# A change to a kernel

A Trainium2 kernel in raw Bass. Each change is traced through the code before it is run; then its result is given, and at the end why.

## The inputs

From the reference program:

~~~python
kernel_name = 'mk_gnn_resnorm_d4_gnn_r32_f0b73e'
~~~

The reference program's inputs, by name, type and shape:

~~~text
x: float32 [3125, 128]
src: int32 [100000]
dst: int32 [100000]
edge_attr_32: float32 [100000, 32]
edge_type_9: int32 [100000]
edge_weight: float32 [100000]
L0_gnn_W1: float32 [128, 128]
L0_gnn_b1: float32 [128]
L0_gnn_W2: float32 [128, 128]
L0_gnn_b2: float32 [128]
L1_gnn_Wq: float32 [128, 128]
L1_gnn_bq: float32 [128]
L1_gnn_Wk: float32 [128, 128]
L1_gnn_bk: float32 [128]
L1_gnn_Wv: float32 [128, 128]
L1_gnn_bv: float32 [128]
L1_gnn_We: float32 [32, 128]
L1_gnn_Wskip: float32 [128, 128]
L1_gnn_bskip: float32 [128]
L1_gnn_W1: float32 [128, 128]
L1_gnn_b1: float32 [128]
L1_gnn_W2: float32 [128, 128]
L1_gnn_b2: float32 [128]
L3_gnn_weights: float32 [3, 18, 128, 128]
L3_gnn_biases: float32 [3, 18, 128]
~~~

## The kernel

This version passes the check below. Parts that the changes do not touch are left out, as marked.

~~~python
from contextlib import ExitStack
import numpy as np
import concourse.bass as bass
from concourse import mybir
ALU = mybir.AluOpType
ACT = mybir.ActivationFunctionType
F32 = mybir.dt.float32
I32 = mybir.dt.int32
U16 = mybir.dt.uint16
BF16 = mybir.dt.bfloat16
AX = mybir.AxisListType
P = 128
D = 128
N = 3125
E = 100000
BLOCKS = -(-N // P)
ROWS = BLOCKS * P
TILES = -(-E // P)
EDGES = TILES * P
PAD_NODE = ROWS - 1
CHUNK = 5
# ... lines 22 to 24 left out
GROUP = 8
SLOTS = 64
RING = SLOTS // GROUP
ROUNDS = -(-PAIRS // (2 * GROUP))
PAIRS_PAD = ROUNDS * 2 * GROUP
PAIR_BLOCKS = -(-PAIRS_PAD // P)
PAIR_COLS = PAIR_BLOCKS * P
HEADS = 4
# ... lines 33 to 35 left out
RELATIONS = 9
RW = 2 * RELATIONS * D
HW = RELATIONS * D
PIECE = 3 * D
PIECES = HW // PIECE
REC = 4
NODES = 5
WINDOWS = ROWS // NODES
CHUNK_W = 4
REGIONS = 4
# ... lines 46 to 48 left out
W_WAYS = 4
W_GROUPS = -(-(TILES + WINDOWS - 1) // GROUP)
W_PAIRS = W_GROUPS * GROUP
W_BLOCKS = -(-W_PAIRS // P)
W_COLS = W_BLOCKS * P
SPLIT_BLOCKS = -(-SPLITS // P)
SCAT = 17
SCAT_ROUNDS = TILES // (2 * SCAT)
BIG = 1.0e30
# ... lines 58 to 63 stand in the diff
    spent = []
    def __init__(self, nc, stack):
        self.nc, self.stack = nc, stack
    @classmethod
    def clear(cls, nc):
# ... lines 69 to 71 left out
    def sb(self, name, shape, dt=F32):
        return self.stack.enter_context(self.nc.sbuf_tensor(name, shape, dt))
    def sem(self, name):
        s = self.nc.alloc_semaphore(name)
        Memory.spent.append(s)
        return s
class Chain:
    def __init__(self, eng, sem, start=0):
        self.eng, self.sem, self.start, self.n = eng, sem, start, 0
    def __call__(self, ins):
        self.n += 1
        ins.then_inc(self.sem, 1)
        self.eng.wait_ge(self.sem, self.start + self.n)
def pairs_of(ps, half, width):
    return [ps[:, (half * GROUP // 2 + j // 2) * BANK + (j % 2) * (BANK // 2):][:, 0:width] for j in range(GROUP)]
def load_and_record(nc, S, dram, w):
    with ExitStack() as stack:
        m = Memory(nc, stack)
        raw = {k: m.sb("raw_" + k, [P, TILES], I32) for k in ("src", "dst", "next", "type")}
# ... lines 91 to 95 left out
        filled, loaded, placed = m.sem("filled"), m.sem("loaded"), m.sem("placed")
        consts, packed, counted, summed, flagged = (m.sem(n) for n in (
# ... lines 98 to 100 left out
        listed, located = m.sem("listed"), m.sem("located")
        full = E // TILES
        rest = E - full * TILES
        even = full - full % 16
# ... lines 105 to 108 left out
        def _(pool):
# ... lines 110 to 113 left out
            pool.affine_select(out=S["ident"][:, :], in_=S["ident"][:, :], compare_op=ALU.is_equal, fill=0.0,
                               base=0, pattern=[[-1, P]], channel_multiplier=1).then_inc(placed, 1)
            pool.affine_select(out=S["strict"][:, :], in_=S["strict"][:, :], compare_op=ALU.is_gt, fill=0.0,
                               base=0, pattern=[[1, P]], channel_multiplier=-1).then_inc(placed, 1)
            pool.iota(S["col"][:, :], pattern=[[1, P]], base=0, channel_multiplier=0,
                      allow_small_or_imprecise_dtypes=True).then_inc(placed, 1)
            pool.iota(S["part"][:, :], pattern=[[0, 1]], base=0, channel_multiplier=1,
                      allow_small_or_imprecise_dtypes=True).then_inc(placed, 1)
            pool.wait_ge(placed, 4)
        def edge_list(eng, tile, a, start, done):
# ... lines 124 to 126 left out
            eng.dma_start(tile[full:full + 1, 0:rest - start], a[start + full * TILES:E].rearrange("(p c) -> p c", p=1)).then_inc(done, 16)
# ... lines 128 to 189 left out
            link(dve.tensor_tensor(falls[:, :], raw["dst"][:, :], raw["next"][:, :], ALU.is_gt))
# ... lines 191 to 207 left out
def sort_by_key(nc, S, name, field, keys, shift):
    with ExitStack() as stack:
# ... lines 210 to 215 left out
        at = m.sb(name + "_at", [P, TILES])
# ... lines 217 to 219 left out
        first = m.sb(name + "_first", [P, 1])
        ranked, prefixed, order, again = (m.sem(name + n) for n in ("_ranked", "_prefixed", "_order", "_again"))
        rv = S["rec"][:, :].rearrange("p (c r) -> p c r", r=REC)
        STEPS = 5
# ... lines 224 to 257 left out
def scatter_records(nc, S, name, target, attr_from=None, attr_to=None):
    with ExitStack() as stack:
        m = Memory(nc, stack)
        place = m.sb(name + "_place", [P, 2 * SCAT], I32)
        carry = m.sb(name + "_carry", [P, 2 * SCAT * REC])
        feats = m.sb(name + "_feats", [P, 2 * SCAT * EDGE_DIM]) if attr_from is not None else None
        copied = [m.sem(f"{name}_copied{h}") for h in range(2)]
        sent = [m.sem(f"{name}_sent{h}") for h in range(2)]
        fetched = [m.sem(f"{name}_fetched{h}") for h in range(2)]
        aside = m.sem(name + "_aside")
# ... lines 268 to 324 left out
RECORD_PARTS = {"index": 6, "link": 302, "l0": 70, "m0": 30, "project": 22, "maxima": 82, "weigh": 100, "m1": 42, "l2": 76, "norm": 0}
RECORD_PARTS["norm"] = TILES - sum(RECORD_PARTS.values())
def part_of(stage):
    names = list(RECORD_PARTS)
    first = sum(RECORD_PARTS[n] for n in names[:names.index(stage)])
    return first, first + RECORD_PARTS[stage]
class Stair:
    def __init__(self, m, S, name, per, pair_blocks, outputs, stored=False):
        self.name, self.per, self.blocks, self.outputs, self.stored = name, per, pair_blocks, outputs, stored
# ... lines 334 to 336 left out
        self.rows = m.sb(name + "_rows", [P, pair_blocks, P * REC])
# ... lines 338 to 344 left out
        self.count = m.sb(name + "_count", [P, pair_blocks + SPLIT_BLOCKS])
# ... lines 346 to 354 left out
        self.turned_columns = m.sb(name + "_rowsteps", [self.steps_of, P], I32)
def index_stage(nc, S, dram, tag, node_field, records, specs, send=None):
    with ExitStack() as stack:
# ... lines 358 to 360 left out
        wide = m.sb(tag + "_wide", [P, 2, widest])
        below = m.sb(tag + "_below", [P, TILES])
        ready, spread, tiled, stepped, flipped, listed = (m.sem(tag + n) for n in (
            "_iota", "_spread", "_tiled", "_stepped", "_flipped", "_listed"))
        got = [m.sem(f"{tag}_got{k}") for k in range(len(stairs))]
        order, built, turned, kept, filed, saved = (m.sem(tag + n) for n in (
# ... lines 367 to 411 left out
        def _(dve):
            link = Chain(dve, order)
            def climb_of(s, k):
# ... lines 415 to 430 left out
                steps, held_i, count = s.columns, s.held_i, s.count
# ... lines 432 to 513 left out
def sort_by_block(nc, S, dram):
    DIGITS = ((0, 12, 4096.0), (32, 6, 64.0), (64, 0, 1.0))
    ROWS3 = 96
    PIECES = [(lo, min(lo + BANK, TILES)) for lo in range(0, TILES, BANK)]
    with ExitStack() as stack:
# ... lines 519 to 529 left out
        first = m.sb("sb_first", [ROWS3, 1])
        before = m.sb("sb_before", [ROWS3, 1])
        base_i = m.sb("sb_basei", [ROWS3, TILES], I32)
        digits = m.sb("sb_digits", [ROWS3, TILES], BF16)
        place = m.sb("sb_place", [P, TILES])
# ... lines 535 to 625 left out
def send_records(pool, S, dram, stage):
    first, last = part_of(stage)
# ... lines 628 to 630 left out
def link_nodes(nc, S, dram):
    WHOLE, REST = divmod(W_GROUPS, W_WAYS)
    MAIN = KEYS // 16 * 16
    with ExitStack() as stack:
# ... lines 635 to 643 left out
        evicted, saved = ([m.sem(f"ln_{n}{r}") for r in range(REGIONS)] for n in ("evicted", "saved"))
# ... lines 645 to 647 left out
        def _(pool):
            tiles = dram["attr"].rearrange("(t e) d -> t (e d)", e=P)
            first, last = part_of("link")
# ... lines 651 to 683 left out
        def _(pe):
            pe.wait_ge(blank, 2)
            pe.sem_inc(paired, W_WAYS)
            def group(i, q):
                start = i * (W_WAYS * GROUP) + q * GROUP
                _, slots = nc.values_load_multi_w_load_instructions(
                    steps[0:1, bass.ds(start, GROUP)], engines=[mybir.EngineType.PE], min_val=0,
                    max_val=(CHUNK_W * REGIONS - 1) * 2 * P, skip_runtime_bounds_check_because="window numbers modulo the windows held")
# ... lines 692 to 704 left out
        def _(act):
# ... lines 706 to 709 left out
            with act.Fori(0, SPLITS // REGIONS) as i:
                for r in range(REGIONS):
                    ends = act.value_load(steps[0:1, bass.ds(i * REGIONS + (r + 2 * W_COLS), 1)], min_val=W_WAYS + 1,
                                          max_val=W_PAIRS // GROUP + W_WAYS)
# ... lines 714 to 720 left out
        def _(sp):
            with sp.Fori(0, SPLITS // REGIONS) as i:
                for r in range(REGIONS):
                    sp.wait_ge(evicted[r], i + 1)
                    for lo, hi in ((0, MAIN), (MAIN, KEYS)):
                        for k in range(2):
                            sp.dma_start(dram["linked"][k, bass.ds(i * (REGIONS * CHUNK_W) + r * CHUNK_W, CHUNK_W), lo:hi, :].rearrange("w k s -> k w s"),
                                         out[lo:hi, r, :].rearrange("k (w a s) -> k w a s", a=2, s=P)[:, :, k, :]).then_inc(saved[r], 16)
            for r in range(REGIONS):
                sp.wait_ge(saved[r], 64 * (SPLITS // REGIONS + 1))
def linked_sum(nc, S, dram, tag, which, weights=None, biases=None):
    WAYS = 4
    with ExitStack() as stack:
        m = Memory(nc, stack)
        links = m.sb(tag + "_links", [P, WAYS, ROWS])
        landed = [m.sem(f"{tag}_landed{q}") for q in range(WAYS)]
        degree = m.sb(tag + "_degree", [P, ROWS]) if which == 0 else None
        cleared, summed, copied, counted = (m.sem(f"{tag}_{n}") for n in ("cleared", "summed", "copied", "counted"))
        ps, half = S["ps"], ROWS // 2
        table = dram["linked"][which].rearrange("w (n h) s -> (w n) (h s)", n=NODES)
        block = stack.enter_context(nc.Block())
        def fetch(eng, lo, hi):
            for b in range(BLOCKS):
                if b >= WAYS:
                    eng.wait_ge(summed, b - WAYS + 1)
                    if which == 0:
                        eng.wait_ge(counted, b - WAYS + 1)
                eng.dma_start(links[:, b % WAYS, lo:hi], table[b * P:(b + 1) * P, lo:hi]).then_inc(landed[b % WAYS], 16)
# ... lines 749 to 756 left out
        def _(act):
            fetch(act, half, ROWS)
        @block.tensor
        def _(pe):
            pe.wait_ge(cleared, 1)
            for b in range(BLOCKS):
                pe.wait_ge(landed[b % WAYS], 32 * (b // WAYS + 1))
# ... lines 764 to 767 left out
                last.then_inc(summed, 1)
            if which == 0:
# ... lines 770 to 773 left out
                last.then_inc(summed, 1)
            pe.wait_ge(summed, BLOCKS + (which == 0))
        @block.vector
        def _(dve):
            dve.memset(ps[:, :], 0.0).then_inc(cleared, 1)
            if which == 0:
                dve.memset(degree[:, :], 0.0).then_inc(copied, 1)
                dve.wait_ge(copied, 1)
                for b in range(BLOCKS):
                    dve.wait_ge(landed[b % WAYS], 32 * (b // WAYS + 1))
# ... lines 784 to 786 left out
                dve.wait_ge(summed, BLOCKS + 1)
                dve.tensor_copy(sums[:, :, 0:D], ps[:, 0:BLOCKS * D].rearrange("p (b d) -> p b d", d=D)).then_inc(copied, 1)
                dve.tensor_copy(sums[:, :, D], ps[:, BLOCKS * D:BLOCKS * D + BLOCKS]).then_inc(copied, 1)
                dve.wait_ge(copied, 3)
        @block.gpsimd
        def _(pool):
            send_records(pool, S, dram, tag)
def load_columns(nc, S, eng, name, table, start):
    base = table * PAIR_COLS
    limits = [(BLOCKS - 1) * AW, (BLOCKS - 1) * D, (SLOTS - 1) * D]
    _, values = nc.values_load_multi_w_load_instructions(
# ... lines 798 to 811 stand in the diff
        cleared, numbered = m.sem(tag + "_cleared"), m.sem(tag + "_numbered")
        loc, ps = S[name + "_loc"], S["ps"]
        iota = ps[:, 7 * BANK:7 * BANK + P]
        area = ps[:, 7 * BANK + P:7 * BANK + P + PIECE]
        if back:
            y = m.sb(tag + "_y", [P, 2, HW])
            product, biased = m.sem(tag + "_product"), m.sem(tag + "_biased")
            saved = [m.sem(f"{tag}_saved{k}") for k in range(2)]
            s = Stair(m, S, "src", P, PAIR_BLOCKS, None)
            firsts = m.sb("si_firsts", [1, TILES])
            wide = S["rec"][:, 0:2 * PAIR_COLS].rearrange("p (n c) -> p n c", n=2)
            below = S["rec"][:, 2 * PAIR_COLS:2 * PAIR_COLS + TILES]
            tile_rows = s.rows
            full, rest = divmod(TILES, P)
# ... lines 826 to 836 stand in the diff
            return i * (RING * GROUP) + q * GROUP
# ... lines 838 to 849 stand in the diff
                even = TILES // 16 * 16
                sp.dma_start(firsts[0:1, 0:even].rearrange("o (a b) -> o a b", a=16),
                             by_src[0:even, 0:1].rearrange("(a b) o -> o a b", a=16), allow_slow_non_contiguous=True).then_inc(fetched, 16)
                sp.dma_start(firsts[0:1, even:TILES], by_src[even:TILES, 0:1].rearrange("a o -> o a"),
                             allow_slow_non_contiguous=True).then_inc(fetched, 16)
                sp.wait_ge(fetched, 32)
# ... lines 856 to 878 stand in the diff
                pool.iota(below, pattern=[[P, TILES]], base=0, channel_multiplier=0, allow_small_or_imprecise_dtypes=True).then_inc(ready, 1)
                pool.iota(s.limit[:, :], pattern=[[P * P, s.blocks]], base=P, channel_multiplier=P,
                          allow_small_or_imprecise_dtypes=True).then_inc(ready, 1)
                pool.iota(s.pair[:, :], pattern=[[P, s.blocks]], base=0, channel_multiplier=1,
                          allow_small_or_imprecise_dtypes=True).then_inc(ready, 1)
            for g in range(TILE_GROUPS):
                if back and g == ROWS_AT + RING:
                    pool.wait_ge(tiled, 1)
                    pool.nop(nofuse=True)
                    for c in range(s.blocks):
                        pool.indirect_dma_start(out=s.rows[:, c, :], out_offset=None, in_=by_src,
                                                in_offset=bass.IndirectOffsetOnAxis(ap=s.tile_i[:, c:c + 1], axis=0)).then_inc(got_rows, 16)
                freed = g - RING + 3
                if g >= RING:
# ... lines 893 to 898 stand in the diff
        def _(dve):
            if fresh:
                dve.memset(ps[:, 0:BLOCKS * D], 0.0).then_inc(cleared, 1)
            dve.tensor_copy(iota[:, :], S["col"][:, :]).then_inc(numbered, 1)
            dve.wait_ge(numbered, 1)
            def compare(q, start):
                dve.tensor_tensor(hot[:, q], iota[:, :].unsqueeze(1).to_broadcast([P, GROUP, P]),
                                  loc[:, bass.ds(start, GROUP)].unsqueeze(2).to_broadcast([P, GROUP, P]), ALU.is_equal).then_inc(heated[q], 1)
            def bias(b):
                if b >= 2:
                    dve.wait_ge(saved[b % 2], 16 * (b // 2))
                for k in range(PIECES):
                    dve.wait_ge(product, b * PIECES + k + 1)
                    dve.tensor_tensor(y[:, b % 2, k * PIECE:(k + 1) * PIECE], area,
                                      S["ms_b"][:, HW + k * PIECE:HW + (k + 1) * PIECE], ALU.add).then_inc(biased, 1)
            def climb():
# ... lines 915 to 918 left out
                for c in range(s.blocks):
                    link(dve.tensor_scalar(below, s.climb[:, :], s.limit[:, c:c + 1], 0.0, ALU.is_lt, ALU.add,
                                           accum_out=s.count[:, c:c + 1]))
                link(dve.tensor_scalar(s.tile[:, :], s.count[:, 0:s.blocks], 1.0, 1.0, ALU.max, ALU.subtract))
# ... lines 923 to 925 left out
                link(dve.tensor_scalar_min(s.held[:, :], s.blk[:, :], float(BLOCKS - 1)))
                dve.wait_ge(tiled, 1)
                link(dve.tensor_scalar(s.part_i[:, :], s.tile_i[:, :], SLOTS - 1, None, ALU.bitwise_and))
                link(dve.tensor_copy(s.blk[:, :], s.part_i[:, :]))
                for n, (source, factor) in enumerate(((s.held, AW), (s.held, D), (s.blk, D))):
# ... lines 931 to 936 stand in the diff
                                  ALU.subtract).then_inc(built, 1)
            def rows_named():
                t = tile_rows[:, :, :].rearrange("p b (e r) -> p b e r", r=REC)
                dve.wait_ge(carried, 32)
                dve.scalar_tensor_tensor(w[1][0:rest, full, :], t[0:rest, full, :, 1], float(RELATIONS),
                                         t[0:rest, full, :, 2], ALU.mult, ALU.add).then_inc(packed, 1)
# ... lines 943 to 953 stand in the diff
                        climb()
                    if n == FLIP_AT + 1:
                        dve.wait_ge(flipped, 1)
                        dve.tensor_copy(s.turned_columns[:, :], free[0:s.steps_of, 0:P]).then_inc(listed, 1)
                    if n == LOCAL_AT:
# ... lines 959 to 971 stand in the diff
        @block.tensor
        def _(pe):
            for q in range(WAYS):
                pe.sem_inc(summed[q], 1)
            if fresh:
                pe.wait_ge(cleared, 1)
            def landed_group(i, k, lands, pairs=GROUP):
                q = k % WAYS
                columns = load_columns(nc, S, mybir.EngineType.PE, name, 1, start_of(i, k))
# ... lines 981 to 987 stand in the diff
                last.then_inc(summed[q], 1)
            def lands_in(n):
                return max(0, min(GROUP, TILES - n * GROUP))
            def rows_of(b, n):
                pe.wait_ge(heated[n % WAYS], n // WAYS + 1)
                for k in range(PIECES):
                    if b or k:
                        pe.wait_ge(biased, b * PIECES + k)
                    pe.matmul(area, S["x_t"][:, b * D:(b + 1) * D], S["ms_w"][:, HW + k * PIECE:HW + (k + 1) * PIECE],
                              start=True, stop=True).then_inc(product, 1)
            def flatten(n):
                array, k, lo, hi = flats[n]
                pe.wait_ge(built, k + 1)
                for at in range(lo, hi, P):
                    tall = min(P, hi - at)
                    last = pe.transpose(free[:, at - lo:at - lo + tall], wide[0:tall, k, at:at + P], S["ident"][0:tall, 0:tall])
                last.then_inc(flat, 1)
                pe.wait_ge(placed, n + 1)
            if back:
                for n in range(GROUPS):
                    i, k = divmod(n, RING)
# ... lines 1009 to 1011 left out
                    if n == FLIP_AT:
                        pe.wait_ge(stepped, 1)
                        pe.transpose(free[0:s.steps_of, 0:P], s.columns[:, :], S["ident"][:, :]).then_inc(flipped, 1)
                        pe.wait_ge(listed, 1)
                    if n in flat_at:
                        flatten(flat_at[n])
            else:
                with pe.Fori(0, WHOLE) as i:
                    for k in range(RING):
                        landed_group(i, k, GROUP)
                for n in range(WHOLE * RING, GROUPS):
                    landed_group(WHOLE, n - WHOLE * RING, lands_in(n), size(n))
            for q in range(WAYS):
                pe.wait_ge(summed[q], GROUPS // WAYS + (q < GROUPS % WAYS) + 1)
def layer_norm(dve, link, S, rooted, root_of, t, out_of):
    for b in range(CHUNK):
        last = dve.bn_stats(S["stats"][:, b, :], t[:, b * D:(b + 1) * D])
# ... lines 1029 to 1031 left out
        last = dve.bn_aggr(S["moments"][:, b, :], S["stats"][:, b, :])
# ... lines 1033 to 1037 left out
        last = dve.tensor_scalar(out_of(b), t[:, b * D:(b + 1) * D], S["moments"][:, b, 0:1],
                                 S["rstd"][:, b:b + 1], ALU.subtract, ALU.mult)
# ... lines 1040 to 1042 left out
def mlp_layer(nc, S, dram, tag, first):
    with ExitStack() as stack:
# ... lines 1045 to 1055 left out
        averaged, turned, kept, hidden, active, product, biased, gelued, rooted, order, normed = (
            m.sem(f"{tag}_{n}") for n in ("averaged", "turned", "kept", "hidden", "active", "product", "biased",
# ... lines 1058 to 1142 left out
def mlp_and_linked_sum(nc, S, dram, weights, biases):
    WAYS, WIDE = 4, 4
    cuts = [0] + list(range(1, BLOCKS, WIDE)) + [BLOCKS]
    chunks = list(zip(cuts[:-1], cuts[1:]))
    with ExitStack() as stack:
# ... lines 1148 to 1153 left out
        landed = [m.sem(f"f_landed{q}") for q in range(WAYS)]
        cleared, summed, turned, kept, hidden, active, product, biased, gelued, varied, rooted, order, normed = (
# ... lines 1156 to 1160 left out
        table = dram["linked"][1].rearrange("w (n h) s -> (w n) (h s)", n=NODES)
# ... lines 1162 to 1166 left out
        def rows(name, c):
# ... lines 1168 to 1274 left out
def project(nc, S, dram):
    with ExitStack() as stack:
# ... lines 1277 to 1280 left out
        saved = [m.sem(f"qkv_saved{k}") for k in range(2)]
# ... lines 1282 to 1314 left out
        def _(dve):
            for c in range(CHUNKS):
                if c >= 2:
                    dve.wait_ge(saved[c % 2], (c // 2) * 16)
                for b in range(CHUNK):
                    at = (c * CHUNK + b) * D
# ... lines 1321 to 1335 left out
def scores(nc, S, dram):
    STEP = P // EDGE_DIM
    WAYS = 6
    STEPS = -(-PAIRS // STEP)
    WHOLE, TAIL = divmod(STEPS, WAYS)
    with ExitStack() as stack:
# ... lines 1342 to 1349 left out
        landed, featured, placed, turned, kept, heated, product, added, multiplied, scored, saved = (
            [m.sem(f"sc_{n}{h}") for h in range(WAYS)] for n in ("landed", "featured", "placed", "turned",
            "kept", "heated", "product", "added", "multiplied", "scored", "saved"))
# ... lines 1353 to 1358 left out
        def times(q):
# ... lines 1360 to 1449 left out
        def _(pe):
# ... lines 1451 to 1458 left out
            def step(i, q):
                start = i * (WAYS * STEP) + q * STEP
                _, cols = nc.values_load_multi_w_load_instructions(
                    S["dst_steps"][0:1, bass.ds(start + PAIR_COLS, STEP)], engines=[mybir.EngineType.PE], min_val=0,
                    max_val=(BLOCKS - 1) * D, skip_runtime_bounds_check_because="block numbers are counts of blocks")
# ... lines 1464 to 1486 left out
def softmax_maxima(nc, S, dram):
    L = PAIRS_PAD
    HR = HEADS * PAIR_BLOCKS
    with ExitStack() as stack:
        m = Memory(nc, stack)
        turn = m.sb("mx_turn", [P, HR, P])
        node = m.sb("mx_node", [P, L])
# ... lines 1494 to 1499 left out
        back = m.sb("mx_back", [P, HEADS, L])
# ... lines 1501 to 1508 left out
        turned, kept, stored, loaded, order, asked, told, ready, exped, shared, done = (m.sem("mx_" + n) for n in (
# ... lines 1510 to 1518 left out
        def _(pe):
# ... lines 1520 to 1524 left out
            for way in range(4):
# ... lines 1526 to 1529 left out
                src = cross[:, 0:P] if way % 2 == 0 else cross[:, 1:P + 1]
# ... lines 1531 to 1578 left out
        def _(dve):
# ... lines 1580 to 1601 left out
            def carried(way, turn_back, edge, src, out, none, meet, add):
# ... lines 1603 to 1645 left out
def weigh_values(nc, S, dram):
    WAYS, FACED = 6, 3
    OWN = GROUP - FACED
    GROUPS = -(-PAIRS // GROUP)
    WHOLE, REST = divmod(GROUPS, WAYS)
    with ExitStack() as stack:
# ... lines 1652 to 1654 left out
        landed, summed, heated, weighed = ([m.sem(f"wv_{n}{q}") for q in range(WAYS)] for n in ("landed", "summed", "hot", "weighed"))
# ... lines 1656 to 1661 left out
        def start_of(i, q):
            return i * (WAYS * GROUP) + q * GROUP
# ... lines 1664 to 1729 left out
def residual_norm(nc, S, dram, tag, light, out=None):
    with ExitStack() as stack:
# ... lines 1732 to 1736 left out
        varied, rooted, order, normed, saved = (m.sem(f"{tag}_{n}") for n in ("varied", "rooted", "order", "normed", "saved"))
# ... lines 1738 to 1766 left out
        if out is not None:
            @block.sync
            def _(sp):
                whole, cut = (BLOCKS - 1) * P, BLOCKS // 2
                for lo, hi in ((0, cut), (cut, BLOCKS - 1)):
                    sp.wait_ge(normed, hi)
                    sp.dma_start(out[lo * P:hi * P, :].rearrange("(b p) d -> p b d", p=P),
                                 S["x"][:, lo * D:hi * D].rearrange("p (b d) -> p b d", d=D)).then_inc(saved, 16)
                sp.wait_ge(normed, BLOCKS)
                sp.dma_start(out[whole:N, :], S["x"][0:N - whole, (BLOCKS - 1) * D:]).then_inc(saved, 16)
                sp.wait_ge(saved, 48)
def norm_and_messages(nc, S, dram):
    AREAS = 4
    LISTED_AT, FLAT_AT = 3, 5
    with ExitStack() as stack:
        m = Memory(nc, stack)
        y = m.sb("ms_y", [P, 3, HW])
        wide = m.sb("ms_wide", [P, PAIR_COLS])
        tile_rows = m.sb("ms_tiles", [P, PAIR_BLOCKS, P * REC])
        full, rest = divmod(TILES, P)
        turned, kept, product, biased = (m.sem("ms_" + n) for n in ("turned", "kept", "product", "biased"))
        saved = [m.sem(f"ms_saved{k}") for k in range(3)]
        carried, packed, built, flat, placed = (m.sem("ms_" + k) for k in ("carried", "packed", "built", "flat", "placed"))
# ... lines 1790 to 1799 left out
        def keep_rows(eng, b):
            eng.wait_ge(biased, (b + 1) * PIECES)
            eng.dma_start(dram["y_forward"][b * P:(b + 1) * P, :], y[:, b % 3, :]).then_inc(saved[b % 3], 16)
        @block.sync
        def _(sp):
            sp.dma_start(tile_rows[:, 0:full, :], by_dst[0:full * P, :].rearrange("(c p) r -> p c r", p=P)).then_inc(carried, 16)
            sp.dma_start(tile_rows[0:rest, full, :], by_dst[full * P:TILES, :]).then_inc(carried, 16)
            for b in range(0, BLOCKS, 2):
                keep_rows(sp, b)
            for k in range(3):
                sp.wait_ge(saved[k], 16 * ((BLOCKS + 2 - k) // 3))
# ... lines 1811 to 1814 left out
        def _(act):
            def keep(c):
                act.wait_ge(turned, c + 1)
                act.activation(S["x_t"][:, c * CW:(c + 1) * CW], ps[:, 0:CW], ACT.Copy).then_inc(kept, 1)
# ... lines 1819 to 1822 left out
            take_root(1)
            keep(0)
            for b in range(BLOCKS):
                if b % CHUNK == 0 and b // CHUNK + 2 < CHUNKS:
                    take_root(b // CHUNK + 2)
# ... lines 1828 to 1838 stand in the diff
                pe.wait_ge(normed, (c + 1) * CHUNK)
                if c:
                    pe.wait_ge(kept, c)
                for b in range(CHUNK):
                    last = pe.transpose(ps[:, b * D:(b + 1) * D], S["x"][:, c * CW + b * D:c * CW + (b + 1) * D], S["ident"][:, :])
                last.then_inc(turned, 1)
            def flatten():
                pe.wait_ge(built, 1)
                for lo in range(0, TILES, P):
                    tall = min(P, TILES - lo)
                    last = pe.transpose(flattening[:, lo:lo + tall], wide[0:tall, lo:lo + P], S["ident"][0:tall, 0:tall])
                last.then_inc(flat, 1)
            turn(0)
            pe.wait_ge(S["ms_loaded"], 32)
            for b in range(BLOCKS):
                if b % CHUNK == 0:
                    pe.wait_ge(kept, b // CHUNK + 1)
                for k in range(PIECES):
                    n = b * PIECES + k
                    if n >= AREAS:
                        pe.wait_ge(biased, n - AREAS + 1)
# ... lines 1860 to 1866 left out
        def _(dve):
            def list_rows():
                t = tile_rows[:, :, :].rearrange("p b (e r) -> p b e r", r=REC)
                w = wide[:, :].rearrange("p (b e) -> p b e", e=P)
                dve.wait_ge(carried, 32)
                dve.scalar_tensor_tensor(w[0:rest, full, :], t[0:rest, full, :, 0], float(RELATIONS),
                                         t[0:rest, full, :, 2], ALU.mult, ALU.add).then_inc(packed, 1)
                dve.wait_ge(packed, 1)
                dve.scalar_tensor_tensor(w[:, 0:full, :], t[:, 0:full, :, 0], float(RELATIONS),
                                         t[:, 0:full, :, 2], ALU.mult, ALU.add).then_inc(built, 1)
# ... lines 1877 to 1889 left out
            def back(c):
# ... lines 1891 to 1901 left out
            for b in range(BLOCKS):
# ... lines 1903 to 1906 left out
                if b >= 3:
                    dve.wait_ge(saved[b % 3], 16 * (b // 3))
                for k in range(PIECES):
                    n = b * PIECES + k
                    dve.wait_ge(product, n + 1)
                    dve.tensor_tensor(y[:, b % 3, k * PIECE:(k + 1) * PIECE], area(n),
                                      S["ms_b"][:, k * PIECE:(k + 1) * PIECE], ALU.add).then_inc(biased, 1)
                if b == LISTED_AT:
                    list_rows()
            dve.wait_ge(biased, BLOCKS * PIECES)
            dve.wait_ge(normed, BLOCKS)
            dve.wait_ge(built, 1)
def gnn_kernel(nc, ins, out):
    def scratch(name, shape, dt=F32):
        return nc.dram_tensor(name, shape, dt, kind="Internal").ap()
    dram = {
        "rec_by_dst": scratch("rec_by_dst", [EDGES, REC]), "rec_by_src": scratch("rec_by_src", [EDGES, REC]),
        "attr": scratch("attr", [EDGES, EDGE_DIM]), "attr_given": scratch("attr_given", [EDGES, EDGE_DIM]),
        "attr_pairs": scratch("attr_pairs", [PAIR_COLS, P, EDGE_DIM]),
        "linked": scratch("linked", [2, WINDOWS, KEYS, P]), "loc": scratch("loc", [PAIR_COLS, P]),
        "node": scratch("node", [PAIR_COLS * P + P]), "src_firsts": scratch("src_firsts", [TILES]), "kv": scratch("kv", [ROWS, 2 * D]),
# ... lines 1928 to 1931 left out
    with ExitStack() as stack:
        m = Memory(nc, stack)
        S = {
            "ident": m.sb("ident", [P, P]), "strict": m.sb("strict", [P, P]), "ones": m.sb("ones", [P, P]),
            "col": m.sb("col", [P, P]), "part": m.sb("part", [P, 1]), "flag": m.sb("flag_i", [1, 1], I32),
            "x": m.sb("x_rows", [P, BLOCKS * D]),
            "dst_loc": m.sb("dst_loc", [P, PAIR_COLS]), "d_src": m.sb("d_src", [P, PAIR_COLS], I32),
            "dst_steps": m.sb("dst_steps", [1, 3 * PAIR_COLS], I32),
            "w_l0": m.sb("w_l0", [P, 2 * D]), "w_qkvs": m.sb("w_qkvs", [P, 4 * D]), "w_l1": m.sb("w_l1", [P, 2, D]),
            "w_e": m.sb("w_e", [P, 4 * D]), "b_col": m.sb("b_col", [P, 2]), "b_row": m.sb("b_row", [P, 6 * D]),
            "rec": m.sb("rec", [P, TILES * REC]), "pos": m.sb("pos", [P, TILES], I32),
# ... lines 1943 to 1945 left out
        with ExitStack() as first:
            f = Memory(nc, first)
# ... lines 1948 to 1951 left out
            unsorted = nc.values_load(S["flag"][0:1, 0:1], min_val=0, max_val=EDGES)
            with nc.If(unsorted > 0):
                for eng in (nc.gpsimd, nc.scalar, nc.tensor, nc.vector, nc.sync):
                    eng.nop(nofuse=True)
                sort_by_key(nc, S, "bydst", 1, ROWS, 0)
                scatter_records(nc, S, "bydst", dram["rec_by_dst"], dram["attr_given"], dram["attr"])
                reload_records(nc, S, dram)
            with ExitStack() as joined:
# ... lines 1960 to 1963 left out
                S["win_steps"] = j.sb("win_steps", [1, (2 * W_BLOCKS + SPLIT_BLOCKS) * P], I32)
                S["dst_tile"] = j.sb("pair_tiles", [P, PAIR_BLOCKS], I32)
                index_stage(nc, S, dram, "ix", 1, dram["rec_by_dst"],
                            [("win", NODES, W_BLOCKS, [(S["win_lo"], "low"), (S["win_key"], "key"), (S["win_w"], "weight")]),
                             ("dst", P, PAIR_BLOCKS, [(S["dst_loc"], "local"), (S["d_src"], "source")], True)],
                            send="index")
# ... lines 1970 to 1983 left out
        Memory.clear(nc)
        tables = [dram[k].rearrange("n (r d) -> (n r) d", d=D) for k in ("y_forward", "y_back")]
        with ExitStack() as last:
            r = Memory(nc, last)
# ... lines 1988 to 2001 stand in the diff
        "L1_gnn_bskip", "L1_gnn_W1", "L1_gnn_b1", "L1_gnn_W2", "L1_gnn_b2", "L3_gnn_weights", "L3_gnn_biases"]
def kernel(**inputs):
    import numpy as _np
    import concourse.bacc as _bacc
# ... lines 2006 to 2009 left out
    for name in _INS:
        a = _np.ascontiguousarray(inputs[name])
        arrays[f"in_{name}_dram"] = a
        aps[name] = nc.dram_tensor(f"in_{name}_dram", a.shape, _mybir.dt.from_np(a.dtype), kind="ExternalInput").ap()
    out = nc.dram_tensor("out_0_dram", (N, D), F32, kind="ExternalOutput").ap()
# ... lines 2015 to 2017 left out
~~~

## The check

Each version is built for the chip and then run in the instruction-level simulator with its race detector on. The run must end, and the outputs must be finite and agree with the reference within bounds. A version can fail by a data race, a semaphore race, a deadlock, NaN or inf, wrong values, a read of memory that it has not written, or a refusal by the build. The simulator fills memory that was never written with NaN and refuses most reads of bytes that still belong to an earlier tile. The race detector takes semaphore waits and drains, with what follows from them, as order. Queue order serves between TensorE's matmuls and transposes, except in the row-tile case below; on another engine it does not order a compute instruction's write after an earlier compute instruction's read, whatever the distance. It also counts as data races, when nothing orders them, two engines on one PSUM bank and 32-partition quadrant, reads included; two matmuls from different row tiles of one tiling mode into one bank and quadrant; and two Pool instructions in which different Q7 cores both read or both write the same 16 partitions, the cores being counted from each operand's start partition. A wait on an engine's compute instruction covers its earlier compute instructions. Most reads of SBUF or PSUM bytes last written under another tensor's name are refused, padding included.

## Change 1, to the kernel above

~~~diff
--- before.py
+++ after.py
@@ -58,6 +58,7 @@
 NOWHERE = 2 * EDGES
 EPS = 1e-5
 BANK = 512
+HELPED = 6
 assert 2 * GROUP * (RING - 4) >= BLOCKS - 1 + GROUP and PAIRS_PAD % 24 == 0 and PAIRS_PAD + 2 * GROUP <= PAIR_COLS and BLOCKS % CHUNK == 0 and TILES % (2 * SCAT) == 0
 assert ROWS % NODES == 0 and KEYS <= P and SPLITS % REGIONS == 0 and REGIONS * REGION <= 8 * BANK and CHUNK_W * (REGIONS - 1) >= GROUP
 class Memory:
@@ -798,14 +799,20 @@
         S[name + "_steps"][0:1, bass.ds(start + base, GROUP)], engines=[eng], min_val=0, max_val=limits[table],
         skip_runtime_bounds_check_because="counts of blocks and tiles, capped when they were made")
     return values
-def gather_sum(nc, S, dram, tag, name, table, index, fresh=True, back=False):
+def gather_sum(nc, S, dram, tag, name, table, index, rows, fresh=True, back=False):
     width, WAYS = D, 4
     GROUPS = -(-PAIRS // GROUP)
     TILE_GROUPS = -(-TILES // GROUP)
     WHOLE, REST = divmod(GROUPS, RING)
+    HELPERS = {"act": RING // 2 - 1, "sp": RING - 1}
+    QUARTER = P // 4
+    assert WHOLE % 2 == 0 and SLOTS * 2 == P and WHOLE * SLOTS <= HELPED * P
     with ExitStack() as stack:
         m = Memory(nc, stack)
         got = m.sb(tag + "_got", [P, SLOTS * D])
+        aside = {e: m.sb(f"{tag}_aside_{e}", [P, 2 * D]) for e in HELPERS}
+        fetched_rows = {e: [m.sem(f"{tag}_rows_{e}{h}") for h in range(2)] for e in HELPERS}
+        handed = {e: m.sem(f"{tag}_handed_{e}") for e in HELPERS}
         hot = m.sb(tag + "_hot", [P, WAYS, GROUP, P])
         landed = [m.sem(f"{tag}_landed{q}") for q in range(RING)]
         summed, heated = ([m.sem(f"{tag}_{n}{q}") for q in range(WAYS)] for n in ("summed", "hot"))
@@ -826,11 +833,12 @@
             fetched, stored, carried, ready, climbing, tiled, got_rows, stepped, flipped, listed, order, packed, built, flat, placed, filed = (
                 m.sem("si_" + k) for k in ("fetched", "stored", "carried", "ready", "climbing", "tiled", "gotrows", "stepped", "flipped",
                                            "listed", "order", "packed", "built", "flat", "placed", "filed"))
+            copied = m.sem("si_copied")
             by_src = dram["rec_by_src"].rearrange("(t e) r -> t (e r)", e=P)
             free = ps[:, 6 * BANK + P:7 * BANK]
             flats = [(array, k, lo, min(lo + 3 * P, cols)) for k, (array, cols) in enumerate(((S["src_loc"], PAIR_COLS), (S["s_msg"], TILES)))
                      for lo in range(0, cols, 3 * P)]
-            CLIMB_AT, ROWS_AT, FLIP_AT, LOCAL_AT, NAMED_AT, ROWS_BEFORE = 3, 8, 6, 24, 30, 8
+            CLIMB_AT, ROWS_AT, FLIP_AT, LOCAL_AT, NAMED_AT = 3, 8, 6, 24, 36
             flat_at = {(LOCAL_AT, NAMED_AT)[f[1]] + 2 + f[2] // (3 * P): k for k, f in enumerate(flats)}
         block = stack.enter_context(nc.Block())
         def start_of(i, q):
@@ -838,12 +846,50 @@
         beside = {(15 * b) // 4: b for b in range(BLOCKS)} if back else {}
         def size(n):
             return min(GROUP, PAIRS - n * GROUP)
-        def keep_rows(eng, k, first, last):
-            for b in range(first + k, last, 2):
-                eng.wait_ge(biased, (b + 1) * PIECES)
-                eng.dma_start(dram["y_back"][b * P:(b + 1) * P, :], y[:, k, :]).then_inc(saved[k], 16)
-            if last == BLOCKS:
-                eng.wait_ge(saved[k], 16 * ((BLOCKS + 1 - k) // 2))
+        def helper_of(n):
+            return [e for e, k in HELPERS.items() if n < WHOLE * RING and n % RING == k]
+        def tile_of(e, k):
+            return k * SLOTS + HELPERS[e] * GROUP + GROUP - 1
+        helped = {tile_of(e, k) for e in HELPERS for k in range(WHOLE)}
+        def fetch_rows(eng, e, kind, i, h, lo, hi):
+            p = tile_of(e, h)
+            for at in range(lo, hi, GROUP):
+                _, named = nc.values_load_multi_w_load_instructions(
+                    rows[p:p + 1, bass.ds(i * P + at, GROUP)], engines=[kind], min_val=0, max_val=ROWS * RELATIONS - 1,
+                    skip_runtime_bounds_check_because="row numbers are node times relations plus type")
+                for j in range(GROUP):
+                    eng.dma_start(aside[e][at + j:at + j + 1, h * D:(h + 1) * D],
+                                  table[bass.ds(named[j], 1), :]).then_inc(fetched_rows[e][h], 16)
+        def rows_and_tables(eng, e, kind, k):
+            stored = 0
+            for n in range(4 * WHOLE):
+                i, h = divmod(n // 4, 2)
+                while stored * 2 + k < BLOCKS and (15 * (2 * stored + k)) // 8 + 2 <= n:
+                    keep_rows(eng, k, 2 * stored + k)
+                    stored += 1
+                if e == "sp" and n == 6:
+                    eng.wait_ge(listed, 1)
+                    eng.dma_start(S["src_steps"][0:1, :].rearrange("o (c p) -> o c p", p=P), s.turned_columns[:, :]).then_inc(filed, 16)
+                if e == "sp" and n == 14:
+                    eng.wait_ge(built, 1)
+                    eng.dma_start(tile_rows[:, 0:full, :], by_src[0:full * P, :].rearrange("(c p) r -> p c r", p=P)).then_inc(carried, 16)
+                    eng.dma_start(tile_rows[0:rest, full, :], by_src[full * P:TILES, :]).then_inc(carried, 16)
+                if n % 4 == 0 and n >= 8:
+                    eng.wait_ge(handed[e], n // 4 - 1)
+                fetch_rows(eng, e, kind, i, h, n % 4 * QUARTER, (n % 4 + 1) * QUARTER)
+            for b in range(2 * stored + k, BLOCKS, 2):
+                keep_rows(eng, k, b)
+            eng.wait_ge(saved[k], 16 * ((BLOCKS + 1 - k) // 2))
+        def rows_alone(eng, e, kind):
+            for h in range(2):
+                fetch_rows(eng, e, kind, 0, h, 0, P)
+            with eng.Fori(1, WHOLE // 2) as i:
+                for h in range(2):
+                    eng.wait_ge(handed[e], i * 2 + (h - 1))
+                    fetch_rows(eng, e, kind, i, h, 0, P)
+        def keep_rows(eng, k, b):
+            eng.wait_ge(biased, (b + 1) * PIECES)
+            eng.dma_start(dram["y_back"][b * P:(b + 1) * P, :], y[:, k, :]).then_inc(saved[k], 16)
         @block.sync
         def _(sp):
             if back:
@@ -856,23 +902,16 @@
                 sp.dma_start(dram["src_firsts"].rearrange("(a n) -> a n", a=1), firsts[:, :]).then_inc(stored, 16)
                 sp.wait_ge(stored, 16)
                 sp.dma_start(s.climb[:, :], dram["src_firsts"].rearrange("(a n) -> a n", a=1).to_broadcast([P, TILES])).then_inc(climbing, 16)
-                keep_rows(sp, 0, 0, ROWS_BEFORE)
-                sp.wait_ge(listed, 1)
-                sp.dma_start(S["src_steps"][0:1, :].rearrange("o (c p) -> o c p", p=P), s.turned_columns[:, :]).then_inc(filed, 16)
-                sp.wait_ge(built, 1)
-                sp.dma_start(tile_rows[:, 0:full, :], by_src[0:full * P, :].rearrange("(c p) r -> p c r", p=P)).then_inc(carried, 16)
-                sp.dma_start(tile_rows[0:rest, full, :], by_src[full * P:TILES, :]).then_inc(carried, 16)
-                keep_rows(sp, 0, ROWS_BEFORE, BLOCKS)
+                rows_and_tables(sp, "sp", mybir.EngineType.SP, 0)
                 sp.wait_ge(filed, 16)
+            else:
+                rows_alone(sp, "sp", mybir.EngineType.SP)
         @block.scalar
         def _(act):
             if back:
-                keep_rows(act, 1, 0, ROWS_BEFORE)
-                for n, (array, k, lo, hi) in enumerate(flats):
-                    act.wait_ge(flat, n + 1)
-                    act.activation(array[:, lo:hi], free[:, 0:hi - lo], ACT.Copy).then_inc(placed, 1)
-                keep_rows(act, 1, ROWS_BEFORE, BLOCKS)
-                act.wait_ge(placed, len(flats))
+                rows_and_tables(act, "act", mybir.EngineType.Activation, 1)
+            else:
+                rows_alone(act, "act", mybir.EngineType.Activation)
         @block.gpsimd
         def _(pool):
             if back:
@@ -893,6 +932,8 @@
                     pool.wait_ge(summed[freed % WAYS], freed // WAYS + 2)
                     pool.nop(nofuse=True)
                 for c in range(g * GROUP, min((g + 1) * GROUP, TILES)):
+                    if c in helped:
+                        continue
                     pool.indirect_dma_start(out=got[:, (c % SLOTS) * D:(c % SLOTS + 1) * D], out_offset=None, in_=table,
                                             in_offset=bass.IndirectOffsetOnAxis(ap=index[:, c:c + 1], axis=0)).then_inc(landed[g % RING], 16)
         @block.vector
@@ -931,6 +972,14 @@
                     link(dve.tensor_scalar_mul(s.columns[:, n * s.blocks:(n + 1) * s.blocks], source[:, :], float(factor)))
                 dve.engine_nop().then_inc(stepped, 1)
             w = [wide[:, k, :].rearrange("p (b e) -> p b e", e=P) for k in range(2)] if back else None
+            def hand(e, h, count):
+                at = tile_of(e, 0) * D
+                dve.wait_ge(fetched_rows[e][h], count)
+                dve.tensor_copy(got[:, at:at + D], aside[e][:, h * D:(h + 1) * D]).then_inc(handed[e], 1)
+            def place(n):
+                array, k, lo, hi = flats[n]
+                dve.wait_ge(flat, n + 1)
+                dve.tensor_copy(array[:, lo:hi], free[:, 0:hi - lo]).then_inc(placed, 1)
             def locals_of():
                 dve.wait_ge(got_rows, 16 * s.blocks)
                 dve.tensor_tensor(w[0], s.fields[:, :, :, 0], s.base[:, :].unsqueeze(2).to_broadcast([P, s.blocks, P]),
@@ -943,11 +992,18 @@
                 dve.wait_ge(packed, 1)
                 dve.scalar_tensor_tensor(w[1][:, 0:full, :], t[:, 0:full, :, 1], float(RELATIONS),
                                          t[:, 0:full, :, 2], ALU.mult, ALU.add).then_inc(built, 1)
+                dve.wait_ge(built, 2)
+                dve.tensor_copy(S["s_rows"][:, :], wide[:, 1, 0:HELPED * P]).then_inc(copied, 1)
             if back:
                 for n in range(GROUPS):
                     i, q = divmod(n, WAYS)
                     dve.wait_ge(summed[q], i + 1)
                     compare(q, n * GROUP)
+                    for e in helper_of(n):
+                        k = n // RING
+                        hand(e, k % 2, (k // 2 + 1) * (16 * P))
+                    if n - 1 in flat_at:
+                        place(flat_at[n - 1])
                     if n - 1 in beside:
                         bias(beside[n - 1])
                     if n == CLIMB_AT:
@@ -959,13 +1015,16 @@
                         locals_of()
                     if n == NAMED_AT:
                         rows_named()
-                dve.wait_ge(built, 2)
+                dve.wait_ge(copied, 1)
                 dve.wait_ge(listed, 1)
+                dve.wait_ge(placed, len(flats))
             else:
-                with dve.Fori(0, WHOLE) as i:
-                    for k in range(RING):
-                        dve.wait_ge(summed[k % WAYS], i * (RING // WAYS) + (k // WAYS + 1))
-                        compare(k % WAYS, start_of(i, k))
+                with dve.Fori(0, WHOLE // 2) as i:
+                    for k in range(2 * RING):
+                        dve.wait_ge(summed[k % WAYS], i * (2 * RING // WAYS) + (k // WAYS + 1))
+                        compare(k % WAYS, i * (2 * RING * GROUP) + k * GROUP)
+                        for e in helper_of(k):
+                            hand(e, k // RING, (i + 1) * (16 * P))
                 for k in range(REST):
                     dve.wait_ge(summed[k % WAYS], (WHOLE * RING + k) // WAYS + 1)
                     compare(k % WAYS, start_of(WHOLE, k))
@@ -981,7 +1040,10 @@
                 slots = load_columns(nc, S, mybir.EngineType.PE, name, 2, start_of(i, k))
                 pe.wait_ge(heated[q], i * (RING // WAYS) + (k // WAYS + 1))
                 if lands:
-                    pe.wait_ge(landed[k], i * (16 * GROUP) + 16 * lands)
+                    own = k in HELPERS.values()
+                    pe.wait_ge(landed[k], i * (16 * (GROUP - own)) + 16 * (lands - own))
+                for e in helper_of(k):
+                    pe.wait_ge(handed[e], i + 1)
                 for j in range(pairs):
                     last = pe.matmul(ps[:, bass.ds(columns[j], width)], hot[:, q, j, :], got[:, bass.ds(slots[j], width)],
                                      start=False, stop=True, skip_group_check=True)
@@ -1828,11 +1890,13 @@
                 if b % CHUNK == 1 and b + CHUNK < BLOCKS:
                     keep(b // CHUNK + 1)
                 if b == FLAT_AT:
+                    act.wait_ge(built, 1)
+                    act.activation(S["d_rows"][:, :], wide[:, 0:HELPED * P], ACT.Copy).then_inc(placed, 1)
                     act.wait_ge(flat, 1)
                     act.activation(S["d_msg"][:, :], flattening, ACT.Copy).then_inc(placed, 1)
                 if b % 2:
                     keep_rows(act, b)
-            act.wait_ge(placed, 1)
+            act.wait_ge(placed, 2)
         @block.tensor
         def _(pe):
             def turn(c):
@@ -1988,14 +2052,15 @@
             S["src_loc"] = r.sb("src_loc", [P, PAIR_COLS])
             S["d_msg"], S["s_msg"] = (r.sb(n, [P, TILES], I32) for n in ("d_msg", "s_msg"))
             S["src_steps"] = r.sb("src_steps", [1, 3 * PAIR_COLS], I32)
+            S["d_rows"], S["s_rows"] = (r.sb(n, [P, HELPED * P], I32) for n in ("d_rows", "s_rows"))
             with ExitStack() as third:
                 t = Memory(nc, third)
                 S["ms_w"], S["ms_b"], S["x_t"] = (t.sb("ms_" + n, [P, width]) for n, width in (("w", RW), ("b", RW), ("xT", ROWS)))
                 S["ms_loaded"] = t.sem("ms_loaded")
                 mlp_and_linked_sum(nc, S, dram, ins["L3_gnn_weights"], ins["L3_gnn_biases"])
                 norm_and_messages(nc, S, dram)
-                gather_sum(nc, S, dram, "g3", "dst", tables[0], S["d_msg"], back=True)
-            gather_sum(nc, S, dram, "g4", "src", tables[1], S["s_msg"], fresh=False)
+                gather_sum(nc, S, dram, "g3", "dst", tables[0], S["d_msg"], S["d_rows"], back=True)
+            gather_sum(nc, S, dram, "g4", "src", tables[1], S["s_msg"], S["s_rows"], fresh=False)
         residual_norm(nc, S, dram, "n3", False, out=out)
 _INS = ["x", "src", "dst", "edge_attr_32", "edge_type_9", "edge_weight", "L0_gnn_W1", "L0_gnn_b1", "L0_gnn_W2", "L0_gnn_b2",
         "L1_gnn_Wq", "L1_gnn_bq", "L1_gnn_Wk", "L1_gnn_bk", "L1_gnn_Wv", "L1_gnn_bv", "L1_gnn_We", "L1_gnn_Wskip",
~~~

### Trace

1. Hunks in order.
- `HELPED = 6` is a new constant.
- `gather_sum` gains `rows`, `HELPERS = {"act": 3, "sp": 7}`, SBUF tiles `aside` and semaphores `fetched_rows` (two per helper) and `handed`.
- `copied` is new, `NAMED_AT` moves from 30 to 36, and `ROWS_BEFORE` goes.
- New functions are `helper_of`, `tile_of`, `fetch_rows`, `rows_and_tables` and `rows_alone`; `keep_rows` now stores one block.
- The SP and ACT bodies are replaced. Pool skips the tiles in `helped`.
- DVE gains `hand`, `place` and a copy to `s_rows`; its looped form runs two rounds per trip.
- PE expects one landing fewer in helper groups and waits on `handed`.
- `norm_and_messages` writes `d_rows` on ACT, and its final `placed` wait rises to 2.
- `d_rows` and `s_rows` are allocated, and the calls pass them.

2. Sizes. BLOCKS = 25, TILES = 782, RING = 8. `PAIRS` is set in an omitted line. PAIRS_PAD being a multiple of 16 and of 24 suggests 806 pairs (TILES + BLOCKS - 1, padded to 816). Then GROUPS = 101, WHOLE = 12, REST = 5. The asserts hold: 12 is even, 64 * 2 = 128, and 12 * 64 = 768 <= 768.

3. Do `rows` name the right edges? `tile_of("act", k)` is 64k + 31 and for SP it is 64k + 63. With k = 2i + h, the tile is 128i + 64h + 31, so its row numbers lie on partition 64h + 31, columns 128i to 128i + 127 of `wide`. `rows[p:p + 1, bass.ds(i * P + at, GROUP)]` reads exactly these. The last trip is i = 5, ending at column 768, the width of `d_rows`. The largest helped tile is 767, below 782.

4. Who writes `d_rows` and `s_rows`? ACT writes the first after `act.wait_ge(built, 1)`, and the other `placed` increment follows, so the final wait for 2 covers both. DVE writes the second after `dve.wait_ge(built, 2)`; `dve.wait_ge(copied, 1)` closes it before g4. An fp32-to-int32 Copy of values up to 28799 is exact.

5. Pool and PE counts. A helper group has 7 Pool gathers, which is 112 per round. PE waits `i * (16 * (GROUP - own)) + 16 * (lands - own)`, so 112 in the first trip and 224 in the second. In the tail, i = 12 and k = 0..4: k = 3 is a helper index, its tiles are no longer helped, and `lands_in(99)` = 0, so no such wait is issued. The counts agree.

6. Can the new waits on ACT in the `back` form close a circle with DVE? Run `rows_and_tables(act, "act", ..., 1)` from the start.
- n = 0: the loop condition is `(15 * (2 * stored + k)) // 8 + 2 <= n`; with stored = 0, k = 1 it is 1 + 2 = 3 <= 0, false. Rows 0..31 are fetched.
- n = 1 and n = 2: 3 <= n is false. Rows 32..95 are fetched. So far 96 DMAs have been issued, raising `fetched_rows["act"][0]` to at most 96 * 16 = 1536.
- n = 3: 3 <= 3 is true, so `keep_rows(eng, 1, 1)` comes before the fetch of rows 96..127. It executes `eng.wait_ge(biased, (b + 1) * PIECES)` with b = 1; PIECES = 1152 / 384 = 3, so it waits for 6.

7. Who raises `biased` to 6? Only `bias(b)` on DVE, three increments per block. `beside` maps (15 * b) // 4 to b: 0 -> 0, 3 -> 1, 7 -> 2. DVE calls `bias(beside[n - 1])`, so bias(0) runs at n = 1 and bias(1) at n = 4. Through n = 3, `biased` is 3.

8. What does DVE do at n = 3? It issues compare(3), then `for e in helper_of(n)`: 3 % 8 = 3 selects "act". With k = 0 it calls `hand("act", 0, 16 * P)`, whose first instruction is `dve.wait_ge(fetched_rows[e][h], count)` with count 2048. ACT has supplied 1536, and the missing 512 come from the fetch that stands behind its wait for `biased` >= 6. DVE reaches bias(1) only in the next trip. ACT waits for DVE and DVE waits for ACT.

9. Could another engine break the circle? The semaphore is `fetched_rows["act"][0]`: SP increments its own pair, Pool increments `landed`, and PE increments `product`, `summed`, `flat` and `flipped`. No printed line gives either semaphore its missing count. DMA completion order does not matter, since the last 32 DMAs are never issued.

10. Does SP have the same problem? Its rows are b = 0, 2, ...: b = 0 at n = 2 and b = 2 at n = 5. Its hand is at group 7 for quarters 0..3, while bias(0) comes at group 1. Row 2 needs bias(2) at group 8, and quarters 4..7 are needed at group 15. SP alone has slack; ACT's hand falls four groups earlier in each round, and there the slack is gone.

11. A second place. `flat_at` has keys 26, 27, 28, 38, 39, 40, and `beside` also holds 26 (b = 7). DVE at n = 27 runs `place` before `bias(7)`. If PE's call of `rows_of` precedes `flatten` in trip 26, PE waits for `biased` 22 before giving `flat`, which is another circle. The call stands in omitted lines 1009 to 1011, so this remains open; it would come later anyway.

12. Space and memory rules. Growth is 6 KiB for the two row tables and 2 KiB for `aside` per call; the total cannot be formed, since allocations are omitted. DVE reads of `free` in bank 6 remain fenced by `pe.wait_ge(placed, n + 1)`. `hand` writes `got` slot 31 or 63 after `compare(n)`, whose wait on `summed` covers group n - 4 and therefore the slot's previous use, at n - 5 or earlier.

13. In g4, `rows_alone` has no `keep_rows`. Its first loop trip waits `handed` 1, then 2, and DVE supplies these at k = 3 and k = 11 of its trip 0. That form has no circle.

14. Weighing. The circle of steps 6 to 8 is met in g3 at group 3 on every schedule, rests on printed lines alone, and comes before any output is stored. The possible circle at group 26 lies behind it. The forecast is a deadlock between ACT's wait on `biased` and DVE's wait on `fetched_rows["act"][0]`.

Verdict before the run: it deadlocks (chance of passing: 2 in 100).

### Result

The version deadlocked.

~~~text
DeadlockException: Deadlock detected!
simulate(): machine quiescent with 6 timeline(s) still parked — deadlock:
  Core 0: DVE waits for ACT, ACT waits for DVE.
  The program has branches, so an instruction said to be still to come may never run.
  Core 0: DVE is stuck at I-40075 (TensorCopy, kernel.py:978): g3_rows_act0 (Sem135) is 1536 and must be >= 2048. ACT I-27301 (DMACopy, kernel.py:861) would add 16, but comes 3 instructions after I-27279, where ACT is stuck; 671 more instructions would add to it.
  Core 0: ACT is stuck at I-27279 (DMACopy, kernel.py:892): g3_biased (Sem160) is 3 and must be >= 6. DVE I-40118 (TensorTensor, kernel.py:953) would add 1, but comes 23 instructions after I-40075, where DVE is stuck; 71 more instructions would add to it.
  Core 0: PE is stuck at I-67037 (FusedRegOps, just before kernel.py:1048): g3_handed_act (Sem139) is 0 and must be >= 1. DVE I-40075 (TensorCopy, kernel.py:978) would add 1, but DVE is stuck at it; 11 more instructions would add to it.
  Core 0: PL is stuck at I-37765 (EventSemaphore, just before kernel.py:937): g3_summed3 (Sem152) is 1 and must be >= 2. PE I-40992 (Matmult, kernel.py:1048) would add 1, but comes 15 instructions after I-67037, where PE is stuck; 24 more instructions would add to it.
  Core 0: SP is stuck at I-16748 (DMACopy, kernel.py:892): g3_biased (Sem160) is 3 and must be >= 9. DVE I-40118 (TensorTensor, kernel.py:953) would add 1, but comes 23 instructions after I-40075, where DVE is stuck; 71 more instructions would add to it.
~~~

## Trying a fix

Steps 6 to 8 found this: DVE's `g3_rows_act0` 1536 below 2048 and ACT's `g3_biased` 3 below 6 are that circle. Stores must trail bias into a later round. Step 11's order is mended too, and step 5's tail wait: `handed` 13 against 12 hands, likely at group 99.

~~~diff
--- before.py
+++ after.py
@@ -865,5 +865,5 @@
             for n in range(4 * WHOLE):
                 i, h = divmod(n // 4, 2)
-                while stored * 2 + k < BLOCKS and (15 * (2 * stored + k)) // 8 + 2 <= n:
+                while stored * 2 + k < BLOCKS and (15 * (2 * stored + k)) // 8 + 5 <= n:
                     keep_rows(eng, k, 2 * stored + k)
                     stored += 1
@@ -1003,8 +1003,8 @@
                         k = n // RING
                         hand(e, k % 2, (k // 2 + 1) * (16 * P))
+                    if n - 1 in beside:
+                        bias(beside[n - 1])
                     if n - 1 in flat_at:
                         place(flat_at[n - 1])
-                    if n - 1 in beside:
-                        bias(beside[n - 1])
                     if n == CLIMB_AT:
                         climb()
@@ -1043,6 +1043,6 @@
                     own = k in HELPERS.values()
                     pe.wait_ge(landed[k], i * (16 * (GROUP - own)) + 16 * (lands - own))
-                for e in helper_of(k):
-                    pe.wait_ge(handed[e], i + 1)
+                    for e in helper_of(k):
+                        pe.wait_ge(handed[e], i + 1)
                 for j in range(pairs):
                     last = pe.matmul(ps[:, bass.ds(columns[j], width)], hot[:, q, j, :], got[:, bass.ds(slots[j], width)],
~~~

With 5 in place of 2, every store before a quarter of round r needs a bias at group 8r - 2 or earlier, ahead of that round's hand. Bias before `place` matches PE's likely order, and empty tail groups ask for no hand. Later stores still come well before the bias two blocks on needs them. No space or count grows. The risk is a race that the deadlock hid, or left-out lines in another order. Chance of passing: 80 in 100.

The patched version passed the check.

The pass shows that no circle or race is left in the run. It tests none of the three hunks alone, and the `place` order rests on the left-out call of `rows_of`. It was not run on a chip. The patch cures the fault and keeps the helpers. By the forecast's arithmetic 3 in place of 5 would also remove the store circle (not run), so stores are held back further than needed.

## Why change 1 failed

The rule comes from the code: a store queued ahead of the fetches for a hand may wait only for a bias that DVE reaches before that hand. Before the change no gather for DVE's hands stood behind the stores on ACT and SP; Pool issued all the gathers, and DVE waited on a store only two blocks later.

The tail has its own rule: no trip may wait for a hand that DVE never makes. `pe.wait_ge(handed[e], i + 1)` stood outside `if lands:`, and `helper_of(k)` is given the ring index, so it cannot tell a tail group from a helped one.

A chip would hang too: these are semaphore waits that nothing can meet, which the Trainium skill's page "Debugging Trainium Hangs" lists as a cause.

The trace in hindsight. The forecast was right, and steps 6 to 8 decided it. Step 5's "The counts agree" holds for `landed` alone. Its "no such wait is issued" is false for `handed`: the tail group with k = 3 and i = 12 has `lands` = 0 but still waits for 13, and `handed` reaches 12 (the stuck copy plus "11 more"). Step 13 passed g4 without this; its printed tail would hang there as well (not run). Step 2's GROUPS was a guess, but the 25 increments that the message counts for `g3_summed3` put it at 100 or more, so group 99 exists. Step 11's circle rests on left-out lines and was never reached; the patched version runs `bias` before `place`.

To carry over. When fetches and stores are interleaved on one queue, compare each store's wait with the consumer's program order: its producer step must come before the step that needs the fetches behind it. Also run a new wait through the tail trips, where its producer no longer fires.
